# A change to a kernel

A Trainium2 kernel in raw Bass. Each change is traced through the code before it is run; then its result is given, and at the end why.

## The inputs

The reference program's inputs, by name, type and shape:

~~~text
x: float32 [32, 64, 256]
cond_1024: float32 [32, 256]
L0_cond_W_q: float32 [256, 256]
L0_cond_b_q: float32 [256]
L0_cond_W_kv: float32 [256, 512]
L0_cond_b_kv: float32 [512]
L0_cond_no_op_k: float32 [1, 16, 1, 16]
L0_cond_no_op_v: float32 [1, 16, 1, 16]
L0_cond_W_proj: float32 [256, 256]
L0_cond_b_proj: float32 [256]
L0_ffn_router_w: float32 [256, 8]
L0_ffn_router_b: float32 [8]
L0_ffn_w1: float32 [8, 256, 1024]
L0_ffn_b1: float32 [8, 1024]
L0_ffn_w2: float32 [8, 1024, 256]
L0_ffn_b2: float32 [8, 256]
L1_cond_gate_w: float32 [768, 4]
L1_cond_gate_b: float32 [4]
L1_cond_time_w: float32 [256, 8]
L1_cond_time_b: float32 [8]
L1_cond_ew1: float32 [4, 256, 1024]
L1_cond_eb1: float32 [4, 1024]
L1_cond_ew2: float32 [4, 1024, 256]
L1_cond_eb2: float32 [4, 256]
L1_cond_sw1: float32 [256, 1024]
L1_cond_sb1: float32 [1024]
L1_cond_sw2: float32 [1024, 256]
L1_cond_sb2: float32 [256]
L1_ffn_Wr: float32 [256, 8]
L1_ffn_br: float32 [8]
L1_ffn_W1: float32 [8, 256, 1024]
L1_ffn_b1: float32 [8, 1024]
L1_ffn_W2: float32 [8, 1024, 256]
L1_ffn_b2: float32 [8, 256]
L2_cond_Wx: float32 [256, 256]
L2_cond_Wh: float32 [256, 256]
L2_cond_b: float32 [256]
L2_ffn_Wr: float32 [256, 8]
L2_ffn_W1: float32 [8, 256, 1024]
L2_ffn_b1: float32 [8, 1024]
L2_ffn_W2: float32 [8, 1024, 256]
L2_ffn_b2: float32 [8, 256]
L3_cond_w_q: float32 [256, 256]
L3_cond_b_q: float32 [256]
L3_cond_w_k: float32 [256, 256]
L3_cond_b_k: float32 [256]
L3_cond_w_v: float32 [256, 256]
L3_cond_b_v: float32 [256]
L3_cond_w_o: float32 [256, 256]
L3_cond_b_o: float32 [256]
L3_cond_w_f1: float32 [256, 1024]
L3_cond_b_f1: float32 [1024]
L3_cond_w_f2: float32 [1024, 256]
L3_cond_b_f2: float32 [256]
L3_cond_w_ada: float32 [256, 1536]
L3_cond_b_ada: float32 [1536]
L3_ffn_w_gate: float32 [704, 256]
L3_ffn_w_up: float32 [704, 256]
L3_ffn_w_down: float32 [256, 704]
~~~

## The kernel

This version passes the check below. Parts that the changes do not touch are left out, as marked.

~~~python
from contextlib import ExitStack
import numpy as np
import concourse.bass as bass
from concourse import mybir
ALU = mybir.AluOpType
ACT = mybir.ActivationFunctionType
F32 = mybir.dt.float32
BF16 = mybir.dt.bfloat16
I32 = mybir.dt.int32
U32 = mybir.dt.uint32
AX = mybir.AxisListType
P = 128
B = 32
S = 64
D = 256
N = B * S
NT = N // P
KC = D // P
F = 1024
FC = F // P
BLK = 512
NB = N // BLK
TPB = BLK // P
# ... lines 24 to 27 left out
        self.eng, self.sem, self.n = eng, sem, 0
# ... lines 29 to 32 left out
class Sems:
    def __init__(self, nc):
        self.nc, self.stack, self.taken, self.kept = nc, ExitStack(), [], ExitStack()
    def __call__(self, name):
        self.taken.append(self.stack.enter_context(self.nc.semaphore(name)))
        return self.taken[-1]
    def of_pool_dma(self, name):
        return self.kept.enter_context(self.nc.semaphore(name))
# ... lines 41 to 51 left out
        self.stack, self.taken = ExitStack(), []
# ... lines 53 to 59 left out
def setup_phase(nc, sem, st, x, cond):
# ... lines 61 to 63 left out
    with nc.sbuf_tensor("cond_rows", [B, D], F32) as cond_rows, \
            nc.psum_tensor("cond_ps", [P, KC, B], F32) as cond_ps, nc.Block() as block:
# ... lines 66 to 99 left out
def turn_phase(nc, sem, st, tag, src, dst):
    turned, kept = sem(tag + "_turned"), sem(tag + "_kept")
    with nc.psum_tensor(tag + "_ps", [P, 8, 4, P], F32) as ps, nc.Block() as block:
# ... lines 103 to 123 left out
def l0_cond_phase(nc, sem, st, srcT, dstT, W_q, b_q, W_kv, b_kv, no_op_k, no_op_v, W_proj, b_proj):
    with ExitStack() as mem:
# ... lines 126 to 148 left out
        w_in = sem("l0_w_in")
# ... lines 150 to 171 left out
        def _(pe):
# ... lines 173 to 186 left out
            def turn(b):
                for c in range(KC):
                    g = b * KC + c
                    pe.wait_ge(att_done, (b + 1) * TPB)
                    if g >= 2:
                        pe.wait_ge(attT_kept, g - 1)
                    for j in range(TPB):
                        last = pe.transpose(t_ps[:, g % 2, j, :], att[:, b * TPB + j, c * P:(c + 1) * P], st.ident[:, :])
                    last.then_inc(att_turned, 1)
# ... lines 196 to 211 left out
        def _(act):
# ... lines 213 to 231 left out
            for b in range(NB):
                if b + 1 < NB:
                    keep_turned(b + 1)
                for c in range(KC):
                    act.wait_ge(out_made, b * KC + c + 1)
                    act.activation(dstT[:, c, b * BLK:(b + 1) * BLK], o_ps[:, c, :], ACT.Identity,
                                   bias=bp[:, c:c + 1]).then_inc(out_kept, 1)
            act.wait_ge(out_kept, KC * NB)
        @block.vector
        def _(dve):
# ... lines 242 to 263 left out
            for j in range(2):
                dve.tensor_tensor(sc[:, j, :, :], sc[:, j, :, :], top[:, :, :], ALU.subtract).then_inc(shifted, 1)
# ... lines 266 to 288 left out
def split_products(pe, out, lhs, rhs, first, last):
    for i, (a, b) in enumerate(((0, 0), (0, 1), (1, 0))):
        ins = pe.matmul(out, lhs[a], rhs[b], start=(first and i == 0), stop=(last and i == 2))
    return ins
def moe_phase(nc, sem, st, tag, srcT, acc, gates, experts, func):
    E = sum(w1.shape[0] for w1, _, _ in experts)
# ... lines 295 to 297 left out
    CREDIT = 4
    names = "b_in b_turned b_kept b1_set src_hi src_split up_done act_done hi_done h_ready y_done y_free w_in w_hi w_split".split()
    b_in, b_turned, b_kept, b1_set, src_hi, src_split, up_done, act_done, hi_done, h_ready, y_done, y_free, w_in, w_hi, w_split = (
        sem(f"{tag}_{x}") for x in names)
    with ExitStack() as mem:
        sb = lambda name, shape, dt=F32: mem.enter_context(nc.sbuf_tensor(f"{tag}_{name}", shape, dt))
        w1s = [[sb(f"w1_{i}{x}", [P, KC, F], F32R) for x in ("hi", "lo")] for i in range(2)]
        w2s = [[sb(f"w2_{i}{x}", [P, FC, D], F32R) for x in ("hi", "lo")] for i in range(2)]
        xs = [sb(f"x_{x}", [P, KC, N], F32R) for x in ("hi", "lo")]
        hs = [sb(f"h_{x}", [P, FC, BLK], F32R) for x in ("hi", "lo")]
        hf = sb("hf", [P, CREDIT, BLK])
        b1T = sb("b1T", [P, E * FC])
        b1 = [sb(f"b1{i}", [P, FC]) for i in range(2)]
        w1_raw = srcT[:, 0, :].rearrange("p (c f) -> p c f", c=KC)
        w2_raw = srcT[:, 1, :].rearrange("p (c d) -> p c d", c=FC)
        w1_first = hf[:, :, :].rearrange("p a b -> p (a b)").rearrange("p (c f) -> p c f", c=KC)
        first_in = [sem(f"{tag}_first_in{i}") for i in (1, 2)]
        h_ps = mem.enter_context(nc.psum_tensor(tag + "_h_ps", [P, CREDIT, BLK], F32))
        y_ps = mem.enter_context(nc.psum_tensor(tag + "_y_ps", [P, 2, TPB, D], F32))
        block = mem.enter_context(nc.Block())
        def load(sp, W1, W2, e, nth):
            sp.wait_ge(w_split, 2 * nth)
            sp.dma_start(w1_raw, W1[e].rearrange("(c p) f -> p c f", p=P)).then_inc(w_in, 16)
            sp.dma_start(w2_raw, W2[e].rearrange("(c p) d -> p c d", p=P)).then_inc(w_in, 16)
        @block.sync
        def _(sp):
            W1, _, W2 = experts[0]
            sp.dma_start(w1_first, W1[0].rearrange("(c p) f -> p c f", p=P)).then_inc(first_in[0], 16)
            row = 0
            for _, bias, _ in experts:
                n = bias.shape[0] * FC
                sp.dma_start(st.b1rows[row:row + n, :], bias.rearrange("e (c p) -> (e c) p", p=P)).then_inc(b_in, 16)
                row += n
            sp.wait_ge(src_split, 2)
            sp.dma_start(w2_raw, W2[0].rearrange("(c p) d -> p c d", p=P)).then_inc(first_in[1], 16)
# ... lines 333 to 337 left out
        def _(pool):
            pool.wait_ge(src_hi, 2)
            pool.tensor_tensor(xs[1][:, 1, :], srcT[:, 1, :], xs[0][:, 1, :].bitcast(F32), ALU.subtract).then_inc(src_split, 1)
            pool.wait_ge(w_hi, 2)
            pool.tensor_tensor(w2s[0][1][:, :, :], w2_raw, w2s[0][0][:, :, :].bitcast(F32), ALU.subtract).then_inc(w_split, 1)
            def split(e, buf):
                pool.wait_ge(w_hi, 2 * e + 2)
                pool.tensor_tensor(w1s[buf][1][:, :, :], w1_raw, w1s[buf][0][:, :, :].bitcast(F32), ALU.subtract).then_inc(w_split, 1)
                pool.tensor_tensor(w2s[buf][1][:, :, :], w2_raw, w2s[buf][0][:, :, :].bitcast(F32), ALU.subtract).then_inc(w_split, 1)
# ... lines 347 to 351 left out
        def step(pe, n, j, expert):
            buf, blk = (j // NB) % 2, j % NB
            if j % NB == 0:
                pe.wait_ge(w_split, expert * 2 + 1)
            for f in range(FC):
                pe.wait_ge(act_done, n * FC + (f + 1))
                for k in range(KC):
                    last = split_products(pe, h_ps[:, f % CREDIT, :], [w[:, k, f * P:(f + 1) * P] for w in w1s[buf]],
                                          [x[:, k, blk * BLK:(blk + 1) * BLK] for x in xs], k == 0, k == KC - 1)
                last.then_inc(up_done, 1)
            if j % NB == 0:
                pe.wait_ge(w_split, expert * 2 + 2)
            for tt in range(TPB):
                if tt % 2 == 0:
                    pe.wait_ge(y_free, n * TPB + (tt + 2))
                for f in range(FC):
                    if tt == 0:
                        pe.wait_ge(h_ready, n * FC + (f + 1 + CREDIT))
                    last = split_products(pe, y_ps[:, j % 2, tt, :], [h[:, f, tt * P:(tt + 1) * P] for h in hs],
                                          [w[:, f, :] for w in w2s[buf]], f == 0, f == FC - 1)
                if tt % 2 == 1:
                    last.then_inc(y_done, 2)
        @block.tensor
        def _(pe):
            pe.wait_ge(b_in, 16 * len(experts))
            pe.transpose(h_ps[:, CREDIT - 1, 0:E * FC], st.b1rows[0:E * FC, :], st.ident[0:E * FC, 0:E * FC]).then_inc(b_turned, 1)
            pe.wait_ge(b_kept, 1)
# ... lines 379 to 384 left out
        def activate(act, n, j, expert):
            buf = (j // NB) % 2
            if j % NB == 0:
                act.activation(b1[buf][:, :], b1T[:, bass.ds(expert * FC, FC)], ACT.Copy).then_inc(b1_set, 1)
                act.wait_ge(b1_set, expert + 1)
            for f in range(FC):
                act.wait_ge(up_done, n * FC + (f + 1))
                act.wait_ge(h_ready, n * FC + (f + 1))
                act.activation(hf[:, f % CREDIT, :], h_ps[:, f % CREDIT, :], func, bias=b1[buf][:, f:f + 1]).then_inc(act_done, 1)
        @block.scalar
        def _(act):
            act.wait_ge(b_turned, 1)
            act.activation(b1T[:, :], h_ps[:, CREDIT - 1, 0:E * FC], ACT.Copy).then_inc(b_kept, 1)
            act.activation(xs[0][:, 0, :], srcT[:, 0, :], ACT.Copy).then_inc(src_hi, 1)
            act.wait_ge(b_kept, 1)
            act.sem_inc(act_done, CREDIT)
# ... lines 401 to 406 left out
        def _(dve):
            dve.tensor_copy(xs[0][:, 1, :], srcT[:, 1, :]).then_inc(src_hi, 1)
            dve.sem_inc(y_free, 2 * TPB)
            dve.sem_inc(h_ready, CREDIT)
            dve.wait_ge(src_hi, 2)
            dve.tensor_tensor(xs[1][:, 0, :], srcT[:, 0, :], xs[0][:, 0, :].bitcast(F32), ALU.subtract).then_inc(src_split, 1)
            dve.wait_ge(first_in[0], 16)
            dve.tensor_copy(w1s[0][0][:, :, :], w1_first).then_inc(w_hi, 1)
            dve.wait_ge(w_hi, 1)
            dve.tensor_tensor(w1s[0][1][:, :, :], w1_first, w1s[0][0][:, :, :].bitcast(F32), ALU.subtract).then_inc(w_split, 1)
            dve.wait_ge(first_in[1], 16)
            dve.tensor_copy(w2s[0][0][:, :, :], w2_raw).then_inc(w_hi, 1)
            def weights_hi(e, buf):
                dve.wait_ge(w_in, e * 32)
                dve.tensor_copy(w1s[buf][0][:, :, :], w1_raw).then_inc(w_hi, 1)
                dve.tensor_copy(w2s[buf][0][:, :, :], w2_raw).then_inc(w_hi, 1)
            def split(n):
                for f in range(FC):
                    dve.wait_ge(act_done, n * FC + (f + 1 + CREDIT))
                    dve.tensor_copy(hs[0][:, f, :], hf[:, f % CREDIT, :]).then_inc(hi_done, 1)
                    dve.wait_ge(hi_done, n * FC + (f + 1))
                    dve.tensor_tensor(hs[1][:, f, :], hf[:, f % CREDIT, :], hs[0][:, f, :].bitcast(F32),
                                      ALU.subtract).then_inc(h_ready, 1)
            def add(n, j, expert):
                for tt in range(TPB):
                    t = (j % NB) * TPB + tt
                    dve.wait_ge(y_done, n * TPB + (tt - tt % 2 + 2))
                    dve.scalar_tensor_tensor(out=acc[:, t, :], in0=y_ps[:, j % 2, tt, :],
                                             scalar=gates[:, t, bass.ds(expert, 1)], in1=acc[:, t, :],
                                             op0=ALU.mult, op1=ALU.add).then_inc(y_free, 1)
            with dve.Fori(0, looped) as p:
                for j in range(2 * NB):
                    n = p * (2 * NB) + j
                    split(n)
                    if j == 1:
                        weights_hi(2 * p + 1, 1)
                    if j == NB + 1:
                        weights_hi(2 * p + 2, 0)
                    add(n, j, p * 2 + j // NB)
            for j in range(rest * NB):
                n = looped * 2 * NB + j
                split(n)
                if j == 1 and rest == 2:
                    weights_hi(E - 1, 1)
                add(n, j, looped * 2 + j // NB)
            dve.wait_ge(y_free, (E * NB + 2) * TPB)
ROW = D + 8
PADS = BLK
def dispatch_phase(nc, sem, st, tag, srcT, rows, sums):
    NS = PADS // P
    with ExitStack() as mem:
# ... lines 458 to 472 left out
        names = "c0 c1 chain turned kept gates_in mask_in pos_made key_made hot_made hot_used rows_made stored".split()
# ... lines 474 to 493 left out
        def _(sp):
            sp.dma_start(sums[0:N, :].rearrange("(t p) d -> p t d", p=P), st.res[:, :, :]).then_inc(stored, 16)
            sp.wait_ge(c1, 6)
            sp.dma_start(sums[N:N + PADS, :].rearrange("(t p) d -> p t d", p=P), zero[:, :, 0:D]).then_inc(stored, 16)
            sp.dma_start(rows[N:N + PADS, :].rearrange("(t p) d -> p t d", p=P), zero[:, :, :]).then_inc(stored, 16)
            sp.wait_ge(kept, NT // 2)
            sp.wait_ge(gates_in, 1)
            sp.dma_start(rows[0:N, :].rearrange("(t p) d -> p t d", p=P), tok[:, :, :]).then_inc(stored, 16)
            sp.wait_ge(stored, 64)
        @block.tensor
        def _(pe):
# ... lines 505 to 515 left out
            for e in range(E8):
                for t in range(NT):
                    n = e * NT + t
                    pe.wait_ge(hot_made, n + 1)
                    pe.matmul(row_ps[:, e * NS * 3:(e + 1) * NS * 3], hot[:, n % HOTS, :],
                              grouped[:, e, t, :, :].rearrange("p j k -> p (j k)"), start=(n == 0), stop=(t == NT - 1),
                              skip_group_check=True).then_inc(hot_used, 1)
# ... lines 523 to 531 left out
        def _(dve):
# ... lines 533 to 536 left out
            dve.tensor_tensor(prior[:, :, :], running[:, :, :], st.mask[:, :, :], ALU.subtract).then_inc(mask_in, 1)
# ... lines 538 to 547 left out
            for j in range(NS):
                for k in range(3):
                    last = dve.tensor_tensor(grouped[:, :, :, j, k], in_group[:, j, :, :], bc(numberf[:, :, k], 1, E8), ALU.mult)
            link(last)
            for n in range(E8 * NT):
                if n >= HOTS:
                    dve.wait_ge(hot_used, n - HOTS + 1)
                dve.tensor_scalar(hot[:, n % HOTS, :], places[:, :], place[:, n // NT, n % NT:n % NT + 1], None,
                                  ALU.is_equal).then_inc(hot_made, 1)
            dve.wait_ge(rows_made, 1)
            got = row_ps[:, 0:E8 * NS * 3].rearrange("p (e j k) -> p e j k", e=E8, k=3)
            link(dve.tensor_scalar(row[:, :, :], got[:, :, :, 1], float(P), None, ALU.mult))
            link(dve.tensor_tensor(row[:, :, :], row[:, :, :], got[:, :, :, 0], ALU.add))
# ... lines 561 to 573 stand in the diff
    with ExitStack() as mem:
        sb = lambda name, shape, dt=F32: mem.enter_context(nc.sbuf_tensor(f"{tag}_{name}", shape, dt))
        w1s = [[sb(f"w1_{i}{x}", [P, KC, F], F32R) for x in ("hi", "lo")] for i in range(2)]
        w2s = [[sb(f"w2_{i}{x}", [P, FC, D], F32R) for x in ("hi", "lo")] for i in range(2)]
        xs = [sb(f"x_{x}", [P, KC, slots], F32R) for x in ("hi", "lo")]
        hs = [sb(f"h_{x}", [P, FC, slots], F32R) for x in ("hi", "lo")]
        hf = sb("hf", [P, HB, slots])
# ... lines 581 to 599 stand in the diff
        @block.gpsimd
        def _(pool):
            def gather(e):
                for j, (_, r) in enumerate(tiles):
                    if e >= 3:
                        pool.wait_ge(scaled, (e - 3) * J + j + 1)
# ... lines 606 to 629 stand in the diff
        def _(pe):
            pe.wait_ge(b_in, 16)
            pe.transpose(h_ps[:, 0, 0:E8 * FC], st.b1rows[:, :], st.ident[0:E8 * FC, 0:E8 * FC]).then_inc(b_turned, 1)
            pe.wait_ge(b_kept, 1)
            def turn(e):
                if e >= 1:
                    pe.wait_ge(x_ready, e)
                for j, (a, r) in enumerate(tiles):
                    pe.wait_ge(gathered[(e % 3) * J + j], 16 * (e // 3 + 1))
# ... lines 639 to 648 stand in the diff
                        pe.wait_ge(act_done, n - HB + 1)
                    for k in range(KC):
# ... lines 651 to 669 stand in the diff
            act.activation(b1T[:, :], h_ps[:, 0, 0:E8 * FC], ACT.Copy).then_inc(b_kept, 1)
            act.wait_ge(b_kept, 1)
            def rows_hi(e):
                act.wait_ge(x_turned, e + 1)
                act.activation(xs[0][:, :, :], x_ps[:, :, 0:slots], ACT.Copy).then_inc(x_hi, 1)
            rows_hi(0)
            for e in range(E8):
# ... lines 677 to 682 stand in the diff
                                   bias=b1T[:, n:n + 1]).then_inc(act_done, 1)
                if e + 1 < E8:
# ... lines 685 to 716 stand in the diff
        self.res = sb("res", [P, NT, D])
        self.cT = sb("cT", [P, KC, N])
        self.cT2 = sb("cT2", [P, KC, N])
        self.ident = sb("ident", [P, P])
        self.ones = sb("ones", [P, P])
        self.tri = sb("tri", [P, P])
        self.sel = sb("sel", [B, N])
        self.condT = sb("condT", [P, KC, B])
        self.b1rows = sb("b1rows", [FC * 8, P])
        self.gates = sb("gates", [P, NT, 8])
        self.mask = sb("mask", [P, 8, NT])
        self.slot_row = stack.enter_context(nc.sbuf_tensor("slot_row", [P, 8, 4], U32))
        self.ada = sb("ada", [B, 6 * D])
        self.res_loaded = sem("res_loaded")
E8 = 8
CAPACITY = -(-N * 5 // (E8 * 4))
CHOSEN = N * 2 // E8
class Router:
    def __init__(self, nc, sem, mem, tag, biased):
# ... lines 736 to 738 left out
        self.bias = sb("bias", [P, E8])
# ... lines 740 to 743 left out
        self.w_in, self.logits_made = sem(tag + "_w_in"), sem(tag + "_logits_made")
# ... lines 745 to 747 left out
    def load(self, sp, W, b):
        sp.dma_start(self.w[:, :, :], W.rearrange("(c p) e -> p c e", p=P)).then_inc(self.w_in, 16)
        if b is not None:
            sp.dma_start(self.bias[:, :], b.partition_broadcast(P)).then_inc(self.w_in, 16)
# ... lines 752 to 758 left out
    def logits(self, dve, link):
# ... lines 760 to 764 left out
        link(dve.tensor_tensor(self.g[:, :, :], made, bc(self.bias[:, :], 1, NT), ALU.add))
        return self.g[:, :, :]
    def softmax(self, dve, link):
# ... lines 768 to 770 left out
        dve.tensor_tensor(g, logits, bc(row, 2, E8), ALU.subtract).then_inc(self.shifted, 1)
# ... lines 772 to 779 left out
    def prefix_inputs(self, dve, link, mask, notfirst, running, prior):
        flat = lambda ap: ap.rearrange("p e t -> p (e t)")
        link(dve.tensor_tensor_scan(flat(running), flat(notfirst), flat(mask), 0.0, ALU.mult, ALU.add))
        dve.tensor_tensor(prior, running, mask, ALU.subtract).then_inc(self.mask_made, 1)
# ... lines 784 to 792 left out
def l0_router_phase(nc, sem, st, srcT, W, b):
    with ExitStack() as mem:
# ... lines 795 to 798 left out
        before = sb("before", [P, E8, E8])
# ... lines 800 to 822 left out
        def _(dve):
# ... lines 824 to 835 left out
            link(dve.tensor_scalar(running[:, :, :], r.pos(), float(CAPACITY) + 0.5, None, ALU.is_lt))
            link(dve.tensor_tensor(st.mask[:, :, :], mask[:, :, :], running[:, :, :], ALU.mult))
            link(dve.tensor_tensor(st.gates[:, :, :], r.g[:, :, :], by_tile(st.mask[:, :, :]), ALU.mult))
def l1_router_phase(nc, sem, st, srcT, W, b):
    STEPS, THRESH = 25, 1e-9
    MIDS = 3
    with ExitStack() as mem:
# ... lines 843 to 858 left out
        def _(dve):
# ... lines 860 to 864 left out
            link(dve.tensor_tensor(width[:, :], width[:, :], lo[:, :], ALU.subtract))
            for m in range(MIDS):
                dve.tensor_scalar(quarters[:, m, :], width[:, :], 0.25 * (m + 1), None, ALU.mult)
            link(dve.tensor_tensor(diff[:, :, :], xs[:, :, :], bc(lo[:, :], 2, E8), ALU.subtract))
# ... lines 869 to 874 left out
            with dve.Fori(0, STEPS // 2) as i:
# ... lines 876 to 881 left out
                then(dve.tensor_tensor(diffs[:, :, :, :], bc(xs[:, :, :], 1, MIDS), bc(mid[:, :, :], 3, E8), ALU.subtract))
# ... lines 883 to 896 left out
            link(dve.tensor_tensor(diff[:, :, :], xs[:, :, :], bc(lower, 2, E8), ALU.subtract))
# ... lines 898 to 979 left out
def bias2_phase(nc, sem, st, tag, gates, E, acc, b2s, fresh=False):
    in_, turned, kept = sem(tag + "_in"), sem(tag + "_turned"), sem(tag + "_kept")
    made, added = sem(tag + "_made"), sem(tag + "_added")
    with nc.sbuf_tensor(tag + "_b2", [E, D], F32) as b2, \
            nc.sbuf_tensor(tag + "_gT", [E, N], F32) as gT, \
            nc.psum_tensor(tag + "_g_ps", [P, NB, BLK], F32) as g_ps, \
            nc.psum_tensor(tag + "_y_ps", [P, 4, 512], F32) as y_ps, nc.Block() as block:
# ... lines 987 to 993 left out
        def _(pe):
# ... lines 995 to 998 left out
            for t in range(NT):
# ... lines 1000 to 1002 left out
                pe.matmul(y_ps[:, t % 4, 0:D], gT[:, t * P:(t + 1) * P], b2[:, :], start=True, stop=True).then_inc(made, 1)
# ... lines 1004 to 1009 left out
        def _(dve):
            for t in range(NT):
                dve.wait_ge(made, t + 1)
                if fresh:
                    dve.tensor_copy(acc[:, t, :], y_ps[:, t % 4, 0:D]).then_inc(added, 1)
# ... lines 1015 to 1028 left out
        above, equal, before = sb("above", [B, E4, E4]), sb("equal", [B, E4, E4]), sb("before", [B, E4, E4])
# ... lines 1030 to 1032 left out
        w_in, cst, silu_done = sem("g1_w_in"), sem("g1_const"), sem("g1_silu_done")
# ... lines 1034 to 1121 left out
HID = 704
# ... lines 1123 to 1137 left out
class Quant:
# ... lines 1139 to 1141 left out
        self.scale, self.inv = sb("scale", [P, self.nb]), sb("inv", [P, self.nb])
        self.a, self.low, self.high = (sb(x, [P, self.nb, QB]) for x in ("a", "low", "high"))
    def __call__(self, dve, link, x, out):
        scale, a, low = self.scale[:, :], self.a[:, :, :], self.low[:, :, :]
# ... lines 1146 to 1152 left out
class QuantWeights:
# ... lines 1154 to 1158 left out
        self.w_in, self.rounded, self.stored, self.chain = (sem(f"qw_{x}") for x in ("w_in", "rounded", "stored", "chain"))
    def load(self, sp):
        w_gate, w_up, w_down = self.w
        split, off = HID // P, HID % P
        gu, w_in = self.gu, self.w_in
# ... lines 1164 to 1181 left out
def l2_cond_phase(nc, sem, st, srcT, dstT, Wx, Wh, b, later_weights):
    with ExitStack() as mem:
        rounding = QuantWeights(nc, sem, mem, *later_weights)
        sb = lambda name, shape, dt=F32: mem.enter_context(nc.sbuf_tensor("n2_" + name, shape, dt))
        wx, wh, bias = sb("wx", [P, KC, D]), sb("wh", [P, KC, D]), sb("bias", [P, KC])
        GS = BLK // B
        GROUPS = S // GS
        sums = [[mem.enter_context(nc.psum_tensor(f"n2_sums{i}{c}", [P, BLK], F32)) for c in range(KC)] for i in range(2)]
        w_in = sem("n2_w_in")
# ... lines 1191 to 1239 left out
        def _(act):
            act.wait_ge(w_in, 48)
            for s in range(S):
                for c in range(KC):
                    act.wait_ge(made[c], s + 1)
                    act.activation(dst[:, c, :, s], sums[s // GS % 2][c][:, s % GS * B:(s % GS + 1) * B], ACT.Tanh,
                                   bias=bias[:, c:c + 1]).then_inc(kept[c], 1)
# ... lines 1247 to 1253 left out
def clip_factor(dve, link, sqrt_sem, nth, n2, n, f, scale=1.0):
# ... lines 1255 to 1265 left out
        w_in, made, kept, raised = sem("ada_w_in"), sem("ada_made"), sem("ada_kept"), sem("ada_raised")
# ... lines 1267 to 1372 left out
def l3_linear_phase(nc, sem, st, tag, src, fac, ws, bs, dst, n2, width):
    K = src.shape[2] // P
    M = dst.shape[2]
    cut = [(a, min(a + 512, M)) for a in range(0, M, 512)]
    nparts = M // width
    with ExitStack() as mem:
        sb = lambda name, shape: mem.enter_context(nc.sbuf_tensor(f"{tag}_{name}", shape, F32))
        w, bias, srcT, sq = sb("w", [P, K, M]), sb("bias", [P, M]), sb("srcT", [P, 2, K, P]), sb("sq", [P, 2, M])
        t_ps = mem.enter_context(nc.psum_tensor(tag + "_t_ps", [P, 2, max(K, 4), P], F32))
        o_ps = mem.enter_context(nc.psum_tensor(tag + "_o_ps", [P, 2, len(cut), 512], F32))
        w_in, turned, kept, made = (sem(f"{tag}_{x}") for x in ("w_in", "turned", "kept", "made"))
# ... lines 1384 to 1394 left out
        def _(pe):
            def turn(t):
                if t >= 2:
                    pe.wait_ge(kept, t - 1)
                for k in range(K):
                    last = pe.transpose(t_ps[:, t % 2, k, :], src[:, t, k * P:(k + 1) * P], st.ident[:, :])
                last.then_inc(turned, 1)
# ... lines 1402 to 1481 left out
def l3_attn_phase(nc, sem, st, tag, qkv, out, fac):
    Q2 = 2 * P
    with ExitStack() as mem:
# ... lines 1485 to 1504 left out
        def _(pe):
            def turn(t):
                if t >= 2:
                    pe.wait_ge(k_kept, t - 1)
                    pe.wait_ge(q_kept, KC * (t - 1))
                for i in range(2 * KC):
                    last = pe.transpose(t_ps[:, t % 2, i, :], qkv[:, t, i * P:(i + 1) * P], st.ident[:, :])
                last.then_inc(turned, 1)
            def score(t):
# ... lines 1514 to 1517 left out
                for a in range(2):
                    for c in range(KC):
                        for g in range(4):
                            rows = slice(32 * g, 32 * g + 32)
# ... lines 1522 to 1525 left out
            def weigh(t):
# ... lines 1527 to 1530 left out
                for h in range(H):
                    c, g, j = h // 8, (h % 8) // 2, h % 2
                    for a in range(2):
                        rows = slice(a * S, (a + 1) * S)
# ... lines 1535 to 1580 left out
        def _(dve):
# ... lines 1582 to 1607 left out
            def sums(t):
# ... lines 1609 to 1633 left out
def l3_mobius_phase(nc, sem, st, tag, u, n2u, gate, x, n2x, dst):
    with ExitStack() as mem:
# ... lines 1636 to 1640 left out
        chain, root, spread, z_done, sq_done, thin, tanhed, dots, scaled, final, mid = (
# ... lines 1642 to 1663 left out
        def _(dve):
# ... lines 1665 to 1705 left out
            def scale(t):
                if t >= 4:
                    dve.wait_ge(final, t - 3)
                dve.tensor_scalar(prod[:, t % 4, :], x[:, t, :], a1[:, t:t + 1], None, ALU.mult).then_inc(scaled, 1)
            scale(0)
            for t in range(NT):
                if t + 1 < NT:
                    scale(t + 1)
                dve.wait_ge(scaled, t + 1)
# ... lines 1715 to 1717 left out
def l3_cond(nc, sem, st, x, dst, w):
    l3_ada_phase(nc, sem, st, w["w_ada"], w["b_ada"])
    with ExitStack() as mem:
# ... lines 1721 to 1732 left out
        with nc.sbuf_tensor("l3_hid", [P, NT, F], F32) as hid, nc.sbuf_tensor("l3_nu", [P, NT, 1], F32) as nu2:
# ... lines 1734 to 1747 left out
def l3_ffn_phases(nc, sem, st, src, res, out, kept_gu, kept_dn):
# ... lines 1749 to 1751 left out
    with ExitStack() as keep:
# ... lines 1753 to 1793 left out
        XT, HT = 4, 2
        LAG = 2 * HT
        with ExitStack() as mem:
# ... lines 1797 to 1800 left out
            silu, up, hid = sb("silu", [P, 2, HID]), sb("up", [P, 2, HID]), sb("hid", [P, 2, HT, HID])
# ... lines 1802 to 1805 left out
            half = HID // 2
            g_ps = mem.enter_context(nc.psum_tensor("f_g_ps", [P, 4, 512], F32))
            x_ps = mem.enter_context(nc.psum_tensor("f_x_ps", [P, 4, P], F32))
            h_ps = mem.enter_context(nc.psum_tensor("f_h_ps", [P, 2, 4, P], F32))
            y_ps = mem.enter_context(nc.psum_tensor("f_y_ps", [P, 512], F32))
            names = ("x_abs x_coded x_quanted x_turned x_kept gu_made silu_kept up_kept hid_made h_abs h_coded h_quanted "
                     "h_turned h_kept y_made y_kept y_done chain").split()
            (x_abs, x_coded, x_quanted, x_turned, x_kept, gu_made, silu_kept, up_kept, hid_made, h_abs, h_coded, h_quanted,
             h_turned, h_kept, y_made, y_kept, y_done, chain) = (sem("f_" + x) for x in names)
# ... lines 1815 to 1818 left out
            def _(sp):
                for t in range(NT):
                    sp.wait_ge(y_done, t + 1)
# ... lines 1822 to 1825 left out
            def _(pe):
                def turn_in(t):
# ... lines 1828 to 1832 left out
                    last.then_inc(x_turned, 1)
                def gate_up(t):
# ... lines 1835 to 1838 left out
                    for i in range(4):
                        for k in range(KC):
                            last = pe.matmul(g_ps[:, i, 0:half], xT[:, t % 2, k, :], guT[:, k, i * half:(i + 1) * half],
                                             start=(k == 0), stop=(k == KC - 1))
                    last.then_inc(gu_made, 1)
                def turn_hidden(t):
# ... lines 1845 to 1847 left out
                    for j in range(HC):
                        last = pe.transpose(h_ps[0:rows_of(j), j // 4, j % 4, :], hq[:, t // HT % 2, t % HT, j * P:j * P + rows_of(j)],
                                            st.ident[:, :])
                    last.then_inc(h_turned, 1)
                def down(t):
                    pe.wait_ge(h_kept, t + 1)
                    if t >= 1:
                        pe.wait_ge(y_kept, t)
                    for j in range(HC):
                        r = rows_of(j)
                        last = pe.matmul(y_ps[:, 0:D], hT[0:r, t % 2, j, :], dT[0:r, j, :], start=(j == 0), stop=(j == HC - 1))
                    last.then_inc(y_made, 1)
                turn_in(0)
                for i in range(NT + LAG):
# ... lines 1862 to 1867 left out
                    if i >= LAG:
                        down(i - LAG)
            @block.scalar
            def _(act):
# ... lines 1872 to 1875 left out
                def keep_in(t):
                    act.wait_ge(x_turned, t + 1)
# ... lines 1878 to 1880 left out
                def keep_gate_up(t):
# ... lines 1882 to 1884 left out
                    act.activation(silu[:, t % 2, :].rearrange("p (a b) -> p a b", a=2), g_ps[:, 0:2, 0:half],
                                   ACT.Silu).then_inc(silu_kept, 1)
                    act.activation(up[:, t % 2, :].rearrange("p (a b) -> p a b", a=2), g_ps[:, 2:4, 0:half],
# ... lines 1888 to 1893 left out
                def keep_hidden(t):
# ... lines 1895 to 1897 left out
                    act.activation(hT[:, t % 2, 0:4, :], h_ps[:, 0, :, :], ACT.Copy)
                    act.activation(hT[:, t % 2, 4, :], h_ps[:, 1, 0, :], ACT.Copy)
                    act.activation(hT[0:last_rows, t % 2, 5, :], h_ps[0:last_rows, 1, 1, :], ACT.Copy).then_inc(h_kept, 1)
                def keep_out(t):
# ... lines 1902 to 1904 left out
                    act.activation(y[:, t % 4, :], y_ps[:, 0:D], ACT.Copy).then_inc(y_kept, 1)
# ... lines 1906 to 1948 left out
            def _(pool):
                def scale_in(b):
                    pool.wait_ge(x_coded, b + 1)
                    if b >= 2:
                        pool.wait_ge(x_turned, XT * (b - 1))
                    pool.tensor_tensor(xq[:, b % 2, :, :].rearrange("p t (n q) -> p (t n) q", q=QB), in_blocks(x_codes[:, :]),
                                       bc(x_scale[:, b % 2, :], 2, QB), ALU.mult).then_inc(x_quanted, 1)
                def multiply(t):
# ... lines 1957 to 1960 left out
                    pool.tensor_tensor(hid[:, t // HT % 2, t % HT, :], silu[:, t % 2, :], up[:, t % 2, :],
# ... lines 1962 to 1968 left out
                def add(t):
                    pool.wait_ge(y_kept, t + 1)
                    pool.tensor_tensor(y[:, t % 4, :], y[:, t % 4, :], res[:, t, :], ALU.add).then_inc(y_done, 1)
# ... lines 1972 to 1982 left out
def adaln_ffn_4_layers(nc, a, out):
    with ExitStack() as stack:
        sem = Sems(nc)
        st = State(nc, stack, sem)
        w = lambda prefix, *names: [a[prefix + n] for n in names]
        spare = st.cT2[:, :, :].rearrange("p c (t d) -> p (c t) d", d=D)
        rows = nc.dram_tensor("token_rows", (N + PADS, ROW), F32).ap()
        sums = nc.dram_tensor("token_sums", (N + PADS, D), F32).ap()
        kept_gu = nc.dram_tensor("rounded_gate_up", (P, GT * D), F32).ap()
        kept_dn = nc.dram_tensor("rounded_down", (P, KC * HID), F32).ap()
        setup_phase(nc, sem, st, a["x"], a["cond_1024"])
        turn_phase(nc, sem, st, "t0", st.res, st.cT)
        l0_cond_phase(nc, sem, st, st.cT, st.cT2, *w("L0_cond_", "W_q", "b_q", "W_kv", "b_kv", "no_op_k", "no_op_v", "W_proj", "b_proj"))
# ... lines 1996 to 2002 stand in the diff
        bias2_phase(nc, sem, st, "b21", st.gates, E4 + 1, spare,
                    [a["L1_cond_eb2"], a["L1_cond_sb2"].unsqueeze(0)], fresh=True)
        moe_phase(nc, sem, st, "e1", st.cT, spare, st.gates,
                  [w("L1_cond_", "ew1", "eb1", "ew2"), [x.unsqueeze(0) for x in w("L1_cond_", "sw1", "sb1", "sw2")]],
                  ACT.Gelu_apprx_tanh)
        turn_phase(nc, sem, st, "t2", spare, st.cT)
        l1_router_phase(nc, sem, st, st.cT, *w("L1_ffn_", "Wr", "br"))
        bias2_phase(nc, sem, st, "b22", st.gates, E8, st.res, w("L1_ffn_", "b2"))
        moe_phase(nc, sem, st, "e2", st.cT, st.res, st.gates, [w("L1_ffn_", "W1", "b1", "W2")], ACT.Relu)
        sem.layer_end()
        turn_phase(nc, sem, st, "t3", st.res, st.cT)
        l2_cond_phase(nc, sem, st, st.cT, st.cT2, *w("L2_cond_", "Wx", "Wh", "b"),
                      [*w("L3_ffn_", "w_gate", "w_up", "w_down"), kept_gu, kept_dn])
# ... lines 2016 to 2022 stand in the diff
        sem.layer_end()
        l3_ffn_phases(nc, sem, st, spare, st.res, out, kept_gu, kept_dn)
        sem.stack.close()
        sem.kept.close()
def kernel(**inputs):
    import numpy as _np
    import concourse.bacc as _bacc
    from concourse import mybir as _mybir
    from concourse.bass_utils import run_bass_kernel_spmd as _run
    nc = _bacc.Bacc("TRN2", target_bir_lowering=False, num_devices=1)
    arrays, args = {}, {}
    for name, value in inputs.items():
# ... lines 2035 to 2041 left out
~~~

## The check

Each version is built for the chip and then run in the instruction-level simulator with its race detector on. The run must end, and the outputs must be finite and agree with the reference within bounds. A version can fail by a data race, a semaphore race, a deadlock, NaN or inf, wrong values, a read of memory that it has not written, or a refusal by the build. The simulator fills memory that was never written with NaN and refuses most reads of bytes that still belong to an earlier tile. The race detector takes semaphore waits and drains, with what follows from them, as order. Queue order serves between TensorE's matmuls and transposes, except in the row-tile case below; on another engine it does not order a compute instruction's write after an earlier compute instruction's read, whatever the distance. It also counts as data races, when nothing orders them, two engines on one PSUM bank and 32-partition quadrant, reads included; two matmuls from different row tiles of one tiling mode into one bank and quadrant; and two Pool instructions in which different Q7 cores both read or both write the same 16 partitions, the cores being counted from each operand's start partition. A wait on an engine's compute instruction covers its earlier compute instructions. Most reads of SBUF or PSUM bytes last written under another tensor's name are refused, padding included.

## Change 1, to the kernel above

~~~diff
--- before.py
+++ after.py
@@ -561,13 +561,14 @@
             link(dve.tensor_scalar(miss[:, :, :], got[:, :, :, 2], -1.0, 1.0, ALU.mult, ALU.add))
             link(dve.tensor_tensor(miss[:, :, :], miss[:, :, :], bc(pad[:, :], 1, E8), ALU.mult))
             link(dve.tensor_tensor(st.slot_row[:, :, :], row[:, :, :], miss[:, :, :], ALU.add))
-def routed_moe_phase(nc, sem, st, tag, rows, sums, slots, W1, b1, W2, func, spare):
+def routed_moe_phase(nc, sem, st, tag, rows, sums, slots, W1, b1, W2, func, spares):
     tiles = [(a, min(P, slots - a)) for a in range(0, slots, P)]
     J = len(tiles)
-    names = ("b_in b_turned b_kept w_in w_hi w_split x_turned x_hi x_ready up_done act_done hi_done h_ready "
+    names = ("b_in b_turned b_kept w1_hi w2_hi w1_split w2_split x_turned x_hi x_ready up_done act_done h_ready "
              "y_done scaled res_in").split()
-    b_in, b_turned, b_kept, w_in, w_hi, w_split, x_turned, x_hi, x_ready, up_done, act_done, hi_done, h_ready, \
+    b_in, b_turned, b_kept, w1_hi, w2_hi, w1_split, w2_split, x_turned, x_hi, x_ready, up_done, act_done, h_ready, \
         y_done, scaled, res_in = (sem(f"{tag}_{x}") for x in names)
+    w1_in, w2_in = ([sem(f"{tag}_{x}_in{i}") for i in range(2)] for x in ("w1", "w2"))
     y_out = sem.of_pool_dma(tag + "_y_out")
     gathered = [sem.of_pool_dma(f"{tag}_gathered{i}") for i in range(3 * J)]
     HB = 4
@@ -581,19 +582,23 @@
         taken = sb("taken", [P, 3, J, ROW])
         y = sb("y", [P, 2, J, D])
         b1T = sb("b1T", [P, E8 * FC])
-        w1_raw = spare[:, 0, :].rearrange("p (c f) -> p c f", c=KC)
-        w2_raw = spare[:, 1, :].rearrange("p (c d) -> p c d", c=FC)
+        w1_raw = [s[:, 0, :].rearrange("p (c f) -> p c f", c=KC) for s in spares]
+        w2_raw = [s[:, 1, :].rearrange("p (c d) -> p c d", c=FC) for s in spares]
         h_ps = mem.enter_context(nc.psum_tensor(tag + "_h_ps", [P, HB, 512], F32))
         y_ps = mem.enter_context(nc.psum_tensor(tag + "_y_ps", [P, 2, 2, D], F32))
         x_ps = mem.enter_context(nc.psum_tensor(tag + "_x_ps", [P, KC, 512], F32))
         block = mem.enter_context(nc.Block())
         @block.sync
         def _(sp):
-            sp.dma_start(st.b1rows[:, :], b1.rearrange("e (c p) -> (e c) p", p=P)).then_inc(b_in, 16)
             for e in range(E8):
-                sp.wait_ge(w_split, 2 * e)
-                sp.dma_start(w1_raw, W1[e].rearrange("(c p) f -> p c f", p=P)).then_inc(w_in, 16)
-                sp.dma_start(w2_raw, W2[e].rearrange("(c p) d -> p c d", p=P)).then_inc(w_in, 16)
+                if e >= 2:
+                    sp.wait_ge(w1_split, 2 * (e - 1))
+                sp.dma_start(w1_raw[e % 2], W1[e].rearrange("(c p) f -> p c f", p=P)).then_inc(w1_in[e % 2], 16)
+                if e == 0:
+                    sp.dma_start(st.b1rows[:, :], b1.rearrange("e (c p) -> (e c) p", p=P)).then_inc(b_in, 16)
+                if e >= 2:
+                    sp.wait_ge(w2_split, 2 * (e - 1))
+                sp.dma_start(w2_raw[e % 2], W2[e].rearrange("(c p) d -> p c d", p=P)).then_inc(w2_in[e % 2], 16)
             sp.wait_ge(y_out, 16 * E8 * J)
             sp.dma_start(st.res[:, :, :], sums[0:N, :].rearrange("(t p) d -> p t d", p=P)).then_inc(res_in, 16)
             sp.wait_ge(res_in, 16)
@@ -606,24 +611,15 @@
                     pool.indirect_dma_start(out=taken[0:r, e % 3, j, :], out_offset=None, in_=rows,
                                             in_offset=bass.IndirectOffsetOnAxis(ap=st.slot_row[0:r, e, j:j + 1], axis=0)
                                             ).then_inc(gathered[(e % 3) * J + j], 16)
-            def split(e):
-                pool.wait_ge(w_hi, 2 * e + 1)
-                pool.tensor_tensor(w1s[e % 2][1][:, :, :], w1_raw, w1s[e % 2][0][:, :, :].bitcast(F32), ALU.subtract).then_inc(w_split, 1)
-                pool.wait_ge(w_hi, 2 * e + 2)
-                pool.tensor_tensor(w2s[e % 2][1][:, :, :], w2_raw, w2s[e % 2][0][:, :, :].bitcast(F32), ALU.subtract).then_inc(w_split, 1)
             gather(0)
             gather(1)
-            split(0)
             for e in range(E8):
-                if e + 1 < E8:
-                    split(e + 1)
                 if e + 2 < E8:
                     gather(e + 2)
+                if e >= 1:
+                    pool.wait_ge(y_out, 16 * e * J)
                 for j, (_, r) in enumerate(tiles):
-                    n = e * J + j
-                    pool.wait_ge(scaled, n + 1)
-                    if n >= 1:
-                        pool.wait_ge(y_out, 16 * n)
+                    pool.wait_ge(scaled, e * J + j + 1)
                     pool.indirect_dma_start(out=sums, out_offset=bass.IndirectOffsetOnAxis(ap=st.slot_row[0:r, e, j:j + 1], axis=0),
                                             in_=y[0:r, e % 2, j, :], in_offset=None, compute_op=ALU.add).then_inc(y_out, 16)
         @block.tensor
@@ -639,10 +635,9 @@
                     for k in range(KC):
                         last = pe.transpose(x_ps[:, k, a:a + r], taken[0:r, e % 3, j, k * P:(k + 1) * P], st.ident[0:r, 0:r])
                 last.then_inc(x_turned, 1)
-            turn(0)
-            for e in range(E8):
+            def up(e):
                 pe.wait_ge(x_ready, e + 1)
-                pe.wait_ge(w_split, 2 * e + 1)
+                pe.wait_ge(w1_split, 2 * (e + 1))
                 for f in range(FC):
                     n = e * FC + f
                     if n >= HB:
@@ -651,19 +646,24 @@
                         last = split_products(pe, h_ps[:, f % HB, 0:slots], [w[:, k, f * P:(f + 1) * P] for w in w1s[e % 2]],
                                               [x[:, k, :] for x in xs], k == 0, k == KC - 1)
                     last.then_inc(up_done, 1)
+            def down(e):
+                pe.wait_ge(w2_split, 2 * (e + 1))
+                if e >= 1:
+                    pe.wait_ge(scaled, e * J)
+                for f in range(FC):
+                    pe.wait_ge(h_ready, e * FC + f + 1)
+                    for j, (a, r) in enumerate(tiles):
+                        for i, (h, w) in enumerate(((0, 0), (0, 1), (1, 0))):
+                            last = pe.matmul(y_ps[0:r, j // 2, j % 2, :], hs[h][:, f, a:a + r], w2s[e % 2][w][:, f, :],
+                                             start=(f == 0 and i == 0 and j % 2 == 0), stop=(f == FC - 1 and i == 2),
+                                             skip_group_check=True)
+                last.then_inc(y_done, 1)
+            turn(0)
+            for e in range(E8):
+                up(e)
                 if e + 1 < E8:
                     turn(e + 1)
-                pe.wait_ge(w_split, 2 * e + 2)
-                for j, (a, r) in enumerate(tiles):
-                    if e >= 1 and j % 2 == 0:
-                        pe.wait_ge(scaled, (e - 1) * J + min(j + 2, J))
-                    for f in range(FC):
-                        if j == 0:
-                            pe.wait_ge(h_ready, e * FC + f + 1)
-                        last = split_products(pe, y_ps[0:r, j // 2, j % 2, :], [h[:, f, a:a + r] for h in hs],
-                                              [w[:, f, :] for w in w2s[e % 2]], f == 0, f == FC - 1)
-                    if j % 2 == 1 or j == J - 1:
-                        last.then_inc(y_done, 1)
+                down(e)
         @block.scalar
         def _(act):
             act.wait_ge(b_turned, 1)
@@ -677,6 +677,7 @@
                 for f in range(FC):
                     n = e * FC + f
                     act.wait_ge(up_done, n + 1)
+                    act.activation(hs[0][:, f, :], h_ps[:, f % HB, 0:slots], func, bias=b1T[:, n:n + 1])
                     if n >= HB:
                         act.wait_ge(h_ready, n - HB + 1)
                     act.activation(hf[:, f % HB, :], h_ps[:, f % HB, 0:slots], func,
@@ -685,32 +686,59 @@
                     rows_hi(e + 1)
         @block.vector
         def _(dve):
-            def weights_hi(e):
-                dve.wait_ge(w_in, 32 * (e + 1))
-                dve.tensor_copy(w1s[e % 2][0][:, :, :], w1_raw).then_inc(w_hi, 1)
-                dve.tensor_copy(w2s[e % 2][0][:, :, :], w2_raw).then_inc(w_hi, 1)
+            def w1_high(e):
+                dve.wait_ge(w1_in[e % 2], 16 * (e // 2 + 1))
+                dve.tensor_copy(w1s[e % 2][0][:, :, :], w1_raw[e % 2]).then_inc(w1_hi, 1)
+            def w1_low(e, c):
+                dve.wait_ge(w1_hi, e + 1)
+                dve.tensor_tensor(w1s[e % 2][1][:, c, :], w1_raw[e % 2][:, c, :], w1s[e % 2][0][:, c, :].bitcast(F32),
+                                  ALU.subtract).then_inc(w1_split, 1)
+            def w2_high(e):
+                dve.wait_ge(w2_in[e % 2], 16 * (e // 2 + 1))
+                dve.tensor_copy(w2s[e % 2][0][:, :, :], w2_raw[e % 2]).then_inc(w2_hi, 1)
+            def w2_low(e, c):
+                half = slice(c * FC // 2, (c + 1) * FC // 2)
+                dve.wait_ge(w2_hi, e + 1)
+                dve.tensor_tensor(w2s[e % 2][1][:, half, :], w2_raw[e % 2][:, half, :], w2s[e % 2][0][:, half, :].bitcast(F32),
+                                  ALU.subtract).then_inc(w2_split, 1)
             def rows_lo(e):
                 dve.wait_ge(x_hi, e + 1)
                 dve.tensor_tensor(xs[1][:, :, :], x_ps[:, :, 0:slots], xs[0][:, :, :].bitcast(F32), ALU.subtract).then_inc(x_ready, 1)
-            weights_hi(0)
+            def scale(e):
+                dve.wait_ge(y_done, e + 1)
+                for j, (_, r) in enumerate(tiles):
+                    if e >= 2:
+                        dve.wait_ge(y_out, 16 * (e - 1) * J)
+                    dve.tensor_scalar(y[0:r, e % 2, j, :], y_ps[0:r, j // 2, j % 2, :], taken[0:r, e % 3, j, D + e:D + e + 1],
+                                      None, ALU.mult).then_inc(scaled, 1)
+            w1_high(0)
+            w1_low(0, 0)
+            w1_low(0, 1)
             rows_lo(0)
+            w2_high(0)
+            w2_low(0, 0)
+            w2_low(0, 1)
             for e in range(E8):
+                more = e + 1 < E8
                 for f in range(FC):
                     n = e * FC + f
                     dve.wait_ge(act_done, n + 1)
-                    dve.tensor_copy(hs[0][:, f, :], hf[:, f % HB, :]).then_inc(hi_done, 1)
-                    dve.wait_ge(hi_done, n + 1)
                     dve.tensor_tensor(hs[1][:, f, :], hf[:, f % HB, :], hs[0][:, f, :].bitcast(F32), ALU.subtract).then_inc(h_ready, 1)
-                    if f == FC - 2 and e + 1 < E8:
-                        weights_hi(e + 1)
-                if e + 1 < E8:
+                    if f == 0 and e >= 1:
+                        scale(e - 1)
+                    if f == 2 and more:
+                        w1_high(e + 1)
+                    if f == 3 and more:
+                        w1_low(e + 1, 0)
+                    if f == 4 and more:
+                        w1_low(e + 1, 1)
+                    if f == 6 and more:
+                        w2_high(e + 1)
+                if more:
                     rows_lo(e + 1)
-                for j, (_, r) in enumerate(tiles):
-                    dve.wait_ge(y_done, e * -(-J // 2) + j // 2 + 1)
-                    if e >= 2:
-                        dve.wait_ge(y_out, 16 * ((e - 2) * J + j + 1))
-                    dve.tensor_scalar(y[0:r, e % 2, j, :], y_ps[0:r, j // 2, j % 2, :], taken[0:r, e % 3, j, D + e:D + e + 1],
-                                      None, ALU.mult).then_inc(scaled, 1)
+                    w2_low(e + 1, 0)
+                    w2_low(e + 1, 1)
+            scale(E8 - 1)
 class State:
     def __init__(self, nc, stack, sem):
         sb = lambda name, shape: stack.enter_context(nc.sbuf_tensor(name, shape, F32))
@@ -1996,7 +2024,7 @@
         l0_router_phase(nc, sem, st, st.cT2, *w("L0_ffn_", "router_w", "router_b"))
         bias2_phase(nc, sem, st, "b20", st.gates, E8, st.res, w("L0_ffn_", "b2"))
         dispatch_phase(nc, sem, st, "d0", st.cT2, rows, sums)
-        routed_moe_phase(nc, sem, st, "e0", rows, sums, CAPACITY, *w("L0_ffn_", "w1", "b1", "w2"), ACT.Gelu, st.cT)
+        routed_moe_phase(nc, sem, st, "e0", rows, sums, CAPACITY, *w("L0_ffn_", "w1", "b1", "w2"), ACT.Gelu, [st.cT, st.cT2])
         sem.layer_end()
         turn_phase(nc, sem, st, "t1", st.res, st.cT)
         l1_gates_phase(nc, sem, st, st.cT, *w("L1_cond_", "gate_w", "gate_b", "time_w", "time_b"))
@@ -2016,7 +2044,7 @@
         l2_router_phase(nc, sem, st, st.cT2, *w("L2_ffn_", "Wr"))
         bias2_phase(nc, sem, st, "b23", st.gates, E8, st.res, w("L2_ffn_", "b2"))
         dispatch_phase(nc, sem, st, "d2", st.cT2, rows, sums)
-        routed_moe_phase(nc, sem, st, "e3", rows, sums, CHOSEN, *w("L2_ffn_", "W1", "b1", "W2"), ACT.Gelu, st.cT)
+        routed_moe_phase(nc, sem, st, "e3", rows, sums, CHOSEN, *w("L2_ffn_", "W1", "b1", "W2"), ACT.Gelu, [st.cT, st.cT2])
         sem.layer_end()
         names = "w_q b_q w_k b_k w_v b_v w_o b_o w_f1 b_f1 w_f2 b_f2 w_ada b_ada".split()
         l3_cond(nc, sem, st, st.res, spare, dict(zip(names, w("L3_cond_", *names))))
~~~

### Trace

1. Hunks in order.
 - Signature and names: `spare` becomes `spares`. `w_in/w_hi/w_split/hi_done` become `w1_hi w2_hi w1_split w2_split` plus `w1_in[2]`, `w2_in[2]`. The `sem` count goes from 16 to 20.
 - Raw views: `w1_raw[i]`, `w2_raw[i]` over `st.cT` and `st.cT2`.
 - SP: loads alternate by `e % 2`, gated from e=2.
 - Pool: weight splits removed; `y_out` is waited once per expert.
 - PE: `up`/`down`; `down` loops f outside j, with `start` only on even j.
 - ACT: an extra activation writes `hs[0]`.
 - DVE: all weight splits, the `hs[0]` copy removed, `scale(e-1)` moved to f=0 of expert e.
 - Callers pass `[st.cT, st.cT2]`.

2. Sizes. CAPACITY = 10240/32 = 320, so the tiles are 128, 128, 64 and J=3. CHOSEN = 512 gives J=4. `cT[:, 0, :]` has 2048 columns = 2×1024 for W1, and `[:, 1, :]` = 8×256 for W2. Halves are `slice(0,4)` and `slice(4,8)`. Shapes match, and no SBUF tensor is added.

3. Is `cT2` still live? `dispatch_phase(..., "d0", st.cT2, rows, sums)` stores tokens to `rows` and ends its SP stream on `stored` 64 before the routed phase's block. The routed phase gathers from `rows`. Afterwards layer 1 turns `st.res` into `st.cT`, and `spare` is refilled with `fresh=True`. After e3, `l3_cond` takes `spare` as its destination. The raw views carry the `cT`/`cT2` names and are written by DMA before `w1_high` reads them, so no stale value is needed.

4. Loads. e=0 and e=1 use separate buffers with no wait. At e=2 `wait_ge(w1_split, 2)` needs both lows of expert 0; e=7 needs 12, experts 0 to 5. W2 is alike. Could `w1_in[0]` be met by mixed DMAs? Expert 2's load is issued only after expert 0's lows, which follow DVE's wait for 16. One load per semaphore is in flight; the last even wait, e=6, is 64 = four loads.

5. Reuse of `w1s`. During expert e, `w1_high(e + 1)` at f=2 overwrites what `up(e-1)` read. DVE has passed `act_done` e*8+3, which follows `up_done` e*8+3, and PE completed `up(e-1)` earlier. DVE's own old reads in `w1_low(e-1)` precede `w1_split`, on which `up(e-1)` waited. Both kinds of reader are ordered.

6. Reuse of `w2s`. `w2_high(e + 1)` at f=6 overwrites the buffer of `down(e-1)`. For e=1, `scale(0)` at f=0 waited `y_done` 1, posted by the final matmul of `down(0)`. For e=0, buffer 1 is fresh. Each low half has `dve.wait_ge(w2_hi, e + 1)` before reading the high. `down(7)` waits `w2_split` 16, eight experts by two halves.

7. New ACT write: `act.activation(hs[0][:, f, :], ...)` stands before the `h_ready` wait. Does it overrun `down(e-1)`? It follows `wait_ge(up_done, n + 1)`, and PE issues `down(e-1)` before `up(e)`; matmuls complete in program order by the Trainium skill's tensor-engine page, and the check lets a wait cover earlier instructions. DVE's previous read of `hs[0][f]` preceded `h_ready`, which `down(e-1)` awaited. DVE's new read waits on `act_done` n+1, incremented by the following ACT instruction, which covers the first. `hf` keeps its n-3 guard. Both activations apply the same function and bias, so `hf - hs[0]` is still the residual. The output is F32R, the same form `rows_hi` writes from ACT.

8. `hs[1][f]` is overwritten after `act_done` n+1, hence after `down(e-1)`. The h_ps bank `f % HB` is rewritten only after `act_done` n-3, after both ACT reads of it.

9. PSUM accumulation. `y_ps[:, j // 2, j % 2, :]`: two 256-column halves fill one 2 KiB bank. With f outermost, starting both halves is a danger: by the skill's PSUM page a `first_mm` clears the bank's bits over the written quadrants. Here j=0 starts at f=0, i=0; j=1 has no start, finds its bits clear, overwrites and later adds. No second start comes before the group ends. Tile j=3 has r=128, like j=2, so its quadrants are cleared. For J=3, j=2 starts bank 1 on 64 rows alone. The values are correct.

10. Ownership of y_ps. `down(e)` waits `scaled` e*J, all tiles of `scale(e-1)`. `scale(e)` waits `y_done` e+1. PE and DVE never share a bank unordered. Banks: 4+2+2 = 8.

11. x path. `turn(e+1)` waits `x_ready` e+1. `rows_hi(e+1)` follows `x_turned`, issued after `up(e)`, so `xs[0]` is free. `rows_lo(e+1)` follows `x_hi` and the eighth `act_done`, so `xs[1]` is free too.

12. Scatter. Pool waits `y_out` 16*e*J, then issues J accumulating DMAs together. Do they collide? The skill's DMA page says a read-modify-write beside another access of the same bytes loses data, so rows must differ. One expert's filled slots come from distinct running positions in the mask, hence distinct tokens. Missing slots take `pad`; its construction is left out, but `PADS = BLK` = 512 = NS*P leaves room for one row per slot. The printed lines show no overlap. Whether the detector views an indirect destination by rows or whole is not shown; this is a remaining risk. Between experts the full count orders the adds.

13. Counting `y_out`. Before expert e-1's scatters are issued, Pool already saw 16(e-1)J, the threshold in `scale(e)`; later increments cannot stand in for earlier ones. y buffer e%2 was last read by expert e-2, inside that count. SP's final wait is 16*8*J, everything.

14. `taken` slots. `gather(e+2)` waits `scaled` (e-1)*J+j+1, which follows PE's turn and DVE's gate read of the same slot. The gate read in `scale` is covered by PE's `gathered` wait through `y_done`.

15. Deadlock? Start: DVE splits W1(0), then `rows_lo(0)` after PE `turn(0)` and ACT; then W2(0), needing only its load. PE `up(0)` needs both. Middle e=3: DVE f=0 needs `act_done` 25 and then `y_done` 3; `down(2)` precedes `up(3)` on PE and needs `w2_split` 6 from iteration 1, `scaled` 2J from iteration 2 and `h_ready` 24. `gather(5)` on Pool needs `scaled` from that `scale(2)`; `turn(4)` needs `gather(4)`, issued in Pool iteration 2. `w1_high(4)` needs SP's wait `w1_split` 6, finished in iteration 1. `scale(3)` needs `y_out` 32J, from adds whose `scaled` values came earlier. End: `scale(7)` follows `down(7)`, which needs `scaled` 7J from f=0 of expert 7. No cycle.

16. Semaphore budget: a few more per phase, released at `layer_end` through `sem`; the layer total cannot be formed from printed lines.

17. Weighing. No ordering fault or count mismatch was found. The riskiest new access is the group of concurrent `compute_op=ALU.add` scatters, closed between experts by `pool.wait_ge(y_out, 16 * e * J)` and within one by distinct slot rows. The shared bank is closed by `start=(... and j % 2 == 0)`. The forecast is a pass, with the remaining doubt on a data race in `sums`.

Verdict before the run: it passes the check (chance of passing: 83 in 100).

### Result

The version passed the check. It also gave the right result on a Trainium2 chip.

## Why change 1 passed

A near version failed with a semaphore race:

~~~text
SemaphoreRace: DVE (I-3323) waits for semaphore $158 e0_w1_in >= 16, which can be met by SP (I-1624) (incremented it to 16) and also by SP (I-1627) (incremented it to 32): on hardware the wait may pass after either.
~~~

From that version to this one:

~~~diff
--- before.py
+++ after.py
@@ -565,8 +565,9 @@
     tiles = [(a, min(P, slots - a)) for a in range(0, slots, P)]
     J = len(tiles)
-    names = ("b_in b_turned b_kept w1_in w2_in w1_hi w2_hi w1_split w2_split x_turned x_hi x_ready up_done act_done h_ready "
+    names = ("b_in b_turned b_kept w1_hi w2_hi w1_split w2_split x_turned x_hi x_ready up_done act_done h_ready "
              "y_done scaled res_in").split()
-    b_in, b_turned, b_kept, w1_in, w2_in, w1_hi, w2_hi, w1_split, w2_split, x_turned, x_hi, x_ready, up_done, act_done, h_ready, \
+    b_in, b_turned, b_kept, w1_hi, w2_hi, w1_split, w2_split, x_turned, x_hi, x_ready, up_done, act_done, h_ready, \
         y_done, scaled, res_in = (sem(f"{tag}_{x}") for x in names)
+    w1_in, w2_in = ([sem(f"{tag}_{x}_in{i}") for i in range(2)] for x in ("w1", "w2"))
     y_out = sem.of_pool_dma(tag + "_y_out")
     gathered = [sem.of_pool_dma(f"{tag}_gathered{i}") for i in range(3 * J)]
@@ -593,10 +594,10 @@
                 if e >= 2:
                     sp.wait_ge(w1_split, 2 * (e - 1))
-                sp.dma_start(w1_raw[e % 2], W1[e].rearrange("(c p) f -> p c f", p=P)).then_inc(w1_in, 16)
+                sp.dma_start(w1_raw[e % 2], W1[e].rearrange("(c p) f -> p c f", p=P)).then_inc(w1_in[e % 2], 16)
                 if e == 0:
                     sp.dma_start(st.b1rows[:, :], b1.rearrange("e (c p) -> (e c) p", p=P)).then_inc(b_in, 16)
                 if e >= 2:
                     sp.wait_ge(w2_split, 2 * (e - 1))
-                sp.dma_start(w2_raw[e % 2], W2[e].rearrange("(c p) d -> p c d", p=P)).then_inc(w2_in, 16)
+                sp.dma_start(w2_raw[e % 2], W2[e].rearrange("(c p) d -> p c d", p=P)).then_inc(w2_in[e % 2], 16)
             sp.wait_ge(y_out, 16 * E8 * J)
             sp.dma_start(st.res[:, :, :], sums[0:N, :].rearrange("(t p) d -> p t d", p=P)).then_inc(res_in, 16)
@@ -687,5 +688,5 @@
         def _(dve):
             def w1_high(e):
-                dve.wait_ge(w1_in, 16 * (e + 1))
+                dve.wait_ge(w1_in[e % 2], 16 * (e // 2 + 1))
                 dve.tensor_copy(w1s[e % 2][0][:, :, :], w1_raw[e % 2]).then_inc(w1_hi, 1)
             def w1_low(e, c):
@@ -694,5 +695,5 @@
                                   ALU.subtract).then_inc(w1_split, 1)
             def w2_high(e):
-                dve.wait_ge(w2_in, 16 * (e + 1))
+                dve.wait_ge(w2_in[e % 2], 16 * (e // 2 + 1))
                 dve.tensor_copy(w2s[e % 2][0][:, :, :], w2_raw[e % 2]).then_inc(w2_hi, 1)
             def w2_low(e, c):
~~~

The riskiest point is the double-buffered weight load. SP issues the loads of experts 0 and 1 with no wait between them, because `if e >= 2:` skips the first two trips.

The near version counted both W1 loads on one `w1_in`. `w1_high(0)` waited for 16, and the message says that SP I-1624 (to 16) or I-1627 (to 32) can meet that wait. These are the W1[0] and W1[1] loads: only the W1 loads increment `w1_in`, and SP issues these two first, in that order.

The deciding rule is on the Trainium skill's DMA page: a DMA's 16 comes from engines that finish independently. Two DMAs in flight on one semaphore can therefore mix their counts, and each in-flight slot needs its own where the wait is for less than their full sum. DVE could then copy `w1_raw[0]` before it had all landed.

Here the load increments `w1_in[e % 2]` and DVE waits `16 * (e // 2 + 1)`. Expert 2's load on `w1_in[0]` is issued only after `sp.wait_ge(w1_split, 2 * (e - 1))`, that is 2. Both increments to 2 come from DVE after its wait for 16, so each semaphore has one load in flight. The last even wait, at e=6, is 64 after four loads. W2 has the same form with `w2_split`.

The old kernel let W1 and W2 share `w_in`, but it waited for their full sum, `32 * (e + 1)`, and `w_split` held back the next pair.

The trace in hindsight. The forecast was right. Step 4 decided it: it asked whether mixed DMAs could meet `w1_in[0]` and closed that with the gate on expert 2's load, thresholds 2 and 64. Step 12 left two doubts open: the left-out construction of `pad`, and how the detector views indirect destinations. The pass shows that the concurrent scatter-adds drew no report, and the chip run gave the right result. Step 16 could not form the semaphore total; the build accepted it. Step 17 named the scatters as the riskiest access, while the near run points at the load semaphores, which step 4 had already closed.

To carry over. When a load is double-buffered so that two DMAs can be in flight and a wait is for less than their full sum, check that each buffer has its own completion semaphore, and that the next load on that semaphore is issued only after the consumer has passed its wait for the previous one, or after the previous one's increments have all arrived.
